# A change to a kernel

A Trainium2 kernel in raw Bass. Each change is traced through the code before it is run; then its result is given, and at the end why.

## The inputs

From the reference program:

~~~python
kernel_name = 'mk_perceiver_d2_seqx_r8_70aa50'
~~~

The reference program's inputs, by name, type and shape:

~~~text
x: float32 [2, 128, 256]
ctx_2048: float32 [2, 2048, 256]
L0_xattn_Wq: float32 [256, 2048]
L0_xattn_Wk: float32 [256, 2048]
L0_xattn_Wv: float32 [256, 2048]
L0_xattn_Wo: float32 [2048, 256]
L0_attn_W_in: float32 [256, 768]
L0_attn_b_in: float32 [768]
L0_attn_W_out: float32 [256, 256]
L0_attn_b_out: float32 [256]
L0_attn_gamma: float32 [256]
L0_attn_beta: float32 [256]
L0_ffn_gate_w: float32 [8, 256]
L0_ffn_expert_w: float32 [8, 256, 256]
L0_ffn_expert_b: float32 [8, 256]
L1_xattn_Wq: float32 [256, 256]
L1_xattn_bq: float32 [256]
L1_xattn_Wkv: float32 [256, 512]
L1_xattn_bkv: float32 [512]
L1_xattn_Wp: float32 [256, 256]
L1_xattn_bp: float32 [256]
L1_ffn_w_gate: float32 [1024, 256]
L1_ffn_w_up: float32 [1024, 256]
L1_ffn_w_down: float32 [256, 1024]
~~~

## The kernel

This version passes the check below. Parts that the changes do not touch are left out, as marked.

~~~python
from collections import defaultdict
from contextlib import ExitStack
from itertools import chain
import numpy as np
import concourse.bass as bass
from concourse import mybir
F32 = mybir.dt.float32
BF16 = mybir.dt.bfloat16
FP16 = mybir.dt.float16
FP8 = mybir.dt.float8e4
I32 = mybir.dt.int32
U32 = mybir.dt.uint32
# ... lines 13 to 16 left out
B, S, D = 2, 128, 256
SKV = 2048
KD = D // P
KT = B * SKV // P
KTB = SKV // P
H0, HD0 = 16, 128
H1, HD1 = 16, 16
# ... lines 24 to 50 left out
NB = KT * P // BLK
CHUNK = 1024
NC = KT * P // CHUNK
# ... lines 54 to 57 left out
AHEAD = NB + NB // 2
# ... lines 59 to 62 left out
PAIRS = H1 // DIL
# ... lines 64 to 86 left out
MIX_PE = steps("xT q k v a yT out")
MIX_ACT = (steps("xT k_norm v_norm yT"), steps("xT q k v k_norm v_norm yT out"))
MIX_DVE = (steps("q k v y added"), steps("y"))
MIX_POOL = (steps("gamma beta plus_norm plus_bias turn0 turn1 cos rotated product norms root unit"),
            steps("gamma beta plus_norm plus_bias q k v turn0 turn1 cos rotated product norms root unit added"))
EX_PE = steps("xT gate prod0 prod1 prod2 prod3 prod4 prod5 prod6 prod7 coefT bias")
EX_ACT = steps("xT exp coefT")
EX_DVE = steps("logits best gap where where_f plus_one first second coef0 coef1 coef a0 a1 a2 a3 a4 a5 a6 a7 bias")
QU_PE = steps("xT q qT")
QU_ACT = steps("xT qT0 qT1 qT2 qT3")
QU_DVE = steps("biased amax clamp inverse over up both0 both1")
AT_PE = steps("yT0 out0 yT1 out1")
AT_ACT = steps("yT0 out0 yT1 out1")
AT_DVE = steps("total0 over_total0 over_sum0 total1 over_total1 over_sum1 added1")
AT_POOL = steps("bias added0 added1")
DIL_PE = steps("own xT nat s0 s1 t0 t1 pv")
DIL_ACT = steps("xT nat0 nat1 exp0 exp1 t0 t1")
DIL_DVE = steps("parity apart0 apart1 top0 less0 top1 less1 den inv share over added")
FF_PE = steps("aT g0 u0 g1 u1 g2 u2 g3 u3 mT0 mT1 out")
FF_ACT = (steps("aT tanh0 up0 tanh1 up1 tanh2 up2 tanh3 up3 mT0 mT1"), steps("aT gate0 gate1 gate2 gate3 mT0 mT1"))
FF_POOL = (steps("a_unit a_scaled a_power a_back mid0 mid1 unit0 scaled0 mid2 power0 back0 mid3 unit1 scaled1 power1 back1"),
           steps("unit0"))
MX = steps("amax power scale top bottom up expo units cut")
BLOCKS = (steps("amax clamp over power rounded"), steps("amax clamp over power scaled rounded back"))
BY_POOL = 2
WARM = 10
NORM = steps("cross mix mix_twice experts attend dilated feed")
NORM_STEPS = 4
MIX_AT = dict(norm=(19, 2), again=(20, 0), scaled=(20, 2), plus=(20, 3), xT=(21, 0), qkv0=(21, 1), qkv1=(22, 0),
              turn=(22, 1), squares=(23, 0), product=(23, 1), unit=(23, 1), a=(24, 0), yT=(24, 3), out=(25, 0))
EX_AT = dict(norm=(25, 0), apply=(25, 2), xT=(26, 0), gate=(26, 1), gap=(26, 2), coef=(26, 3), prod0=(27, 0),
             prod1=(27, 2), prod2=(28, 1), prod3=(28, 3), coefT=(29, 0), bias=(29, 1))
# ... lines 119 to 125 stand in the diff
    "units1 scaled1 round1 back1 mT1 down"
QU_AT = dict(norm=(29, 1), apply=(29, 3), xT=(30, 1), q=(30, 3), both=(31, 0), qT=(31, 2), copies=(31, 3))
def spread(ap, dim, n):
    ap = ap.unsqueeze(dim)
    shape = list(ap.shape)
    shape[dim] = n
    return ap.broadcast_to(shape)
def half_of(h, n):
    return slice(h * n // 2, (h + 1) * n // 2)
def flat(ap):
    names = "abcde"[:len(ap.shape) - 1]
    return ap if len(names) == 1 else ap.rearrange(f"p {' '.join(names)} -> p ({' '.join(names)})")
def slots(places):
    return {name: 4 * u + k for name, (u, k) in places.items()}
def woven(text, start):
    at, slot = {}, start
    for group in text.split():
        if slot > 0 and slot % NC == 0:
            slot += 1
        at |= {name: slot for name in group.split("+")}
        slot += 1
    return at
class Side:
    def __init__(self, *stages):
        self.program = chain(*stages)
        self.slot = next(self.program, None)
    def upto(self, slot):
        while self.slot is not None and self.slot <= slot:
            self.slot = next(self.program, None)
# ... lines 155 to 161 left out
        self.shared = shared
# ... lines 163 to 166 left out
class Tiles:
    def __init__(self, nc, stack):
        def sb(name, shape, dt=F32):
            return stack.enter_context(nc.sbuf_tensor(name, shape, dt))
        self.psum = stack.enter_context(nc.psum_tensor("psum", [P, 8 * 512], F32))
# ... lines 172 to 185 left out
        self.qT = upper[:, 0:UNITS * P].rearrange("p (b a r c) -> p b a r c", b=B, r=KG, c=P)
        self.q_both = upper[:, UNITS * P:(UNITS + KG * B) * P].rearrange("p (b h t d) -> p b h t d", b=B, h=H1, t=2)
# ... lines 188 to 190 left out
        self.kT = sb("kT", [P, H1 // KG, KT * P], FP16)
# ... lines 192 to 215 left out
        self.sums = sb("sums", [P, UNITS, NC])
        self.bias = sb("bias", [P, UNITS])
        self.q_scale = sb("q_scale", [P, B, H1])
        self.q_inv = sb("q_inv", [P, B, H1])
# ... lines 220 to 229 left out
    def bank(self, n, m=1):
        return self.psum[:, n * 512:(n + m) * 512]
class CrossTiles:
    def __init__(self, nc, stack, m):
# ... lines 234 to 243 left out
        self.qT = sb("qT", [P, P])
# ... lines 245 to 258 left out
class ContextTiles:
    def __init__(self, nc, stack):
# ... lines 261 to 265 left out
        self.k_amax = sb("k_amax", [P, H1])
        self.k_inv = sb("k_inv", [P, H1])
        self.k_int = sb("k_int", [P, 2, D], BF16)
        self.k_scale = sb("k_scale", [P, 2, H1])
        self.k_full = sb("k_full", [P, D])
        self.k_parts = sb("k_parts", [P, 2, H1, 2, HD1], FP16)
# ... lines 272 to 341 left out
def dve_norm(dve, m, s, b, n, src, room=None):
    sem, base = s[f"ln{b}"], NORM_STEPS * (n - 1)
    dve.bn_stats(m.stats[:, b, :], src).then_inc(sem, 1)
    dve.wait_ge(sem, base + 1)
    dve.bn_aggr(m.moments[:, b, :], m.stats[:, b, :]).then_inc(sem, 1)
    if room is None or not room.shared:
        dve.wait_ge(sem, base + 2)
        dve.tensor_scalar(m.rstd[:, b:b + 1], m.moments[:, b, 1:2], EPS, None, ALU.add).then_inc(sem, 1)
def pool_norm(pool, m, s, b, n, room=None):
    base = NORM_STEPS * (n - 1)
    if room is not None and room.shared:
        pool.wait_ge(s[f"ln{b}"], base + 2)
        pool.tensor_scalar(m.rstd[:, b:b + 1], m.moments[:, b, 1:2], EPS, None, ALU.add).then_inc(s[f"ln{b}"], 1)
    pool.wait_ge(s[f"ln{b}"], base + 3)
    pool.tensor_tensor(m.rstd[:, b:b + 1], m.rstd[:, b:b + 1], m.minus_half[:, 0:1], ALU.pow).then_inc(
        s[f"root{b}"], 1)
def pool_normed(pool, m, s, b, n, room, src, dst):
    pool_norm(pool, m, s, b, n, room)
    if room.shared:
        pool.wait_ge(s[f"root{b}"], n)
        pool.tensor_scalar(dst, src, m.moments[:, b, 0:1], m.rstd[:, b:b + 1], ALU.subtract, ALU.mult).then_inc(
            s[f"ln{b}"], 1)
def dve_normed(dve, m, s, b, n, src, dst):
    dve.wait_ge(s[f"root{b}"], n)
    dve.tensor_scalar(dst, src, m.moments[:, b, 0:1], m.rstd[:, b:b + 1], ALU.subtract, ALU.mult).then_inc(
        s[f"ln{b}"], 1)
def pe_keep_busy(pe, m, room, place, count):
    if not room.shared and len(room.places) > 1:
        for _ in range(count):
# ... lines 371 to 376 stand in the diff
        pe.wait_ge(sem, count)
def pe_turn_batch(pe, m, src, ps):
    for k in range(KD):
        ins = pe.transpose(ps[:, k * P:(k + 1) * P], src[:, k * P:(k + 1) * P], m.ident[:, :])
    return ins
def pe_times(pe, m, b, w, ps):
    for k in range(KD):
        ins = pe.matmul(ps, m.xnT[:, k, b * P:(b + 1) * P], w[:, k, :], start=k == 0, stop=k == KD - 1)
    return ins
def sp_load(sp, m, c, d, s, t):
    c_dram = t["ctx_2048"].rearrange("b (k p) d -> p (b k) d", p=P)
    def context(n):
        tiles = slice(n * GROUP, (n + 1) * GROUP)
        sp.dma_start(c.c_land[:, tiles, :], c_dram[:, tiles, :]).then_inc(s[f"c_in{n}"], 16)
    def late(n):
        tiles = slice(n * LATE, (n + 1) * LATE)
        sp.dma_start(c.late_land[:, tiles, :], c_dram[:, KTB + n * LATE:KTB + (n + 1) * LATE, :]).then_inc(
            s[f"late_in{n}"], 16)
    sp.dma_start(m.x_res[:, :, :], t["x"].rearrange("b s d -> s b d")).then_inc(s["x_in"], 16)
    context(0)
    sp_load_query(sp, c, s, t, 0)
    context(1)
    context(2)
    sp_load_query(sp, c, s, t, 1)
    context(3)
    sp.dma_start(c.wkv_land[:, :, :], t["L1_xattn_Wkv"].rearrange("(k p) n -> p k n", p=P)).then_inc(s["wkv_in"], 16)
    sp.dma_start(d.bkv[:, :], t["L1_xattn_bkv"].partition_broadcast(P)).then_inc(s["bkv_in"], 16)
    sp.wait_ge(s["qk_mm"], 1)
    sp_load_query(sp, c, s, t, 2)
# ... lines 406 to 423 left out
def value_weights(both):
    return both[:, 0:D].rearrange("p (k n) -> p k n", k=KD)
# ... lines 426 to 532 left out
def pool_cross(pool, m, c, d, g, s, side):
    full = d.k_full.rearrange("p (h d) -> p h d", h=H1)
    for u in range(UNITS + 3):
# ... lines 536 to 545 left out
        side.upto(4 * u + 1)
# ... lines 547 to 551 left out
        for kt in (2 * u, 2 * u + 1) if u < H0 else ():
            ints = d.k_int[:, kt % 2, :].rearrange("p (h d) -> p h d", h=H1)
# ... lines 554 to 564 left out
        side.upto(4 * u + 2)
# ... lines 566 to 570 left out
        side.upto(4 * u + 3)
    side.rest()
def pe_query(pe, m, c, s, u):
    b, at = u // H0, u % 2
# ... lines 575 to 583 left out
def pe_fold_key(pe, m, c, s, u):
    ps = m.bank(4)
    pe.wait_ge(s["q_copied"], u + 1)
    for k in range(KD):
        ins = pe.matmul(ps[:, (k + 1) * P:(k + 2) * P], c.wk_h[:, u % 2, k * P:(k + 1) * P], c.qT[:, :],
                        start=True, stop=True)
    ins.then_inc(s["qk_mm"], 1)
def act_query(act, m, c, s, u):
# ... lines 592 to 594 left out
    act.mul(c.qT[:, :], m.bank(4)[:, 0:P], float(UP / np.sqrt(HD0))).then_inc(s["q_copied"], 1)
# ... lines 596 to 694 left out
def first_scores_due(u, q):
    if u < UNITS:
        return ()
    at = NC * (u - UNITS) + q
    return range(sum(DRAIN[:at]), sum(DRAIN[:at + 1]))
def second_scores_due(u, q):
    at = (u - UNITS, q)
    return SECONDS.index(at) if at in SECONDS else None
# ... lines 703 to 706 left out
def pe_cross(pe, m, c, d, g, s, side):
# ... lines 708 to 790 left out
    for u in range(UNITS + 3):
# ... lines 792 to 794 left out
        side.upto(4 * u)
# ... lines 796 to 806 left out
        side.upto(4 * u + 1)
# ... lines 808 to 817 left out
        side.upto(4 * u + 2)
# ... lines 819 to 823 left out
        side.upto(4 * u + 3)
# ... lines 825 to 840 left out
def act_cross(act, m, c, s, side):
# ... lines 842 to 847 left out
    for u in range(UNITS + 3):
# ... lines 849 to 858 left out
        side.upto(4 * u)
        if u + 2 < UNITS:
            act_query(act, m, c, s, u + 2)
        side.upto(4 * u + 1)
# ... lines 863 to 876 left out
        side.upto(4 * u + 2)
# ... lines 878 to 903 left out
        side.upto(4 * u + 3)
    act_exponentials(act, m, s, 0, 3)
def dve_cross(dve, m, c, d, g, s, side):
# ... lines 907 to 920 left out
    for u in range(UNITS + 3):
# ... lines 922 to 947 left out
        side.upto(4 * u)
# ... lines 949 to 951 left out
        side.upto(4 * u + 1)
# ... lines 953 to 961 left out
        side.upto(4 * u + 2)
        if H0 + 2 <= u < H0 + 2 + KT // 4:
            value_round(dve, m, s, 2 * (u - H0 - 2))
        side.upto(4 * u + 3)
# ... lines 966 to 973 left out
def dve_key_tile(dve, m, d, s, kt):
    ps, v_tile = m.bank(5), m.v_raw[:, kt, :]
    heads = d.k_tmp.rearrange("p (h d) -> p h d", h=H1)
# ... lines 977 to 1065 left out
        engine.wait_ge(s["v_rounded_dve"], read // 2 + 1)
    if read > 0:
        engine.wait_ge(s["v_rounded_pool"], (read + 1) // 2)
    tiles = slice(2 * n, 2 * n + 2)
    engine.tensor_tensor(m.v_int[:, tiles, :], m.v_raw[:, tiles, :], spread(m.mix["v_inv"], 1, 2), ALU.mult).then_inc(
        s["v_rounded_pool" if n % 2 else "v_rounded_dve"], 1)
def sp_ahead(sp, a, s, t):
    sp.wait_ge(s["added"], UNITS)
    sp.dma_start(a.expert_wT[:, :, :], t["expert_wT"].rearrange("(k p) n -> p k n", p=P)).then_inc(
        s["expert_in2"], 16)
    sp.dma_start(a.wp1[:, :, :], t["L1_xattn_Wp"].rearrange("(k p) n -> p k n", p=P)).then_inc(s["ahead_in"], 16)
    sp.dma_start(a.bp1[:, :], t["L1_xattn_bp"].partition_broadcast(P)).then_inc(s["ahead_in"], 16)
    sp.dma_start(a.sets[:, :], t["dil_sets"]).then_inc(s["ahead_in"], 16)
def dve_mix(dve, m, x, s, b, room, at):
    sem, w = s[f"mix_dve{b}"], m.mix
    x_b, n_b, m_b = m.x_res[:, b, :], m.xn[:, b, :], x.xm[:, :]
    yield at["norm"]
    dve.wait_ge(s["added"], (b + 1) * H0)
    dve_norm(dve, m, s, b, NORM["mix"], x_b, room)
    yield at["again"]
    if not room.shared:
        dve_normed(dve, m, s, b, NORM["mix"], x_b, n_b)
    dve.wait_ge(s[f"ln{b}"], NORM_STEPS * NORM["mix"])
    dve_norm(dve, m, s, b, NORM["mix_twice"], n_b, room)
    yield at["scaled"]
    if not room.shared:
        dve_normed(dve, m, s, b, NORM["mix_twice"], n_b, m_b)
    for n, parts in enumerate(() if room.shared else room.rounds(3)):
        yield at[f"qkv{n}"]
        cols = slice(parts.start * D, parts.stop * D)
# ... lines 1096 to 1102 stand in the diff
    else:
        dve.wait_ge(sem, MIX_DVE[b]["q"])
    dve.scalar_tensor_tensor(m_b, room[0][:, 0:D], 1.0, x.qkv[:, 0:D], ALU.add, ALU.mult).then_inc(sem, 1)
    yield at["out"]
    if not room.shared:
        dve.wait_ge(s[f"mix_pe{b}"], MIX_PE["out"])
        dve.wait_ge(s[f"mix_pool{b}"], MIX_POOL[b]["plus_bias"])
        dve.tensor_tensor(x_b, x_b, room[2][:, 0:D], ALU.add).then_inc(sem, 1)
def pool_mix(pool, m, x, s, b, room, at):
    sem, w = s[f"mix_pool{b}"], m.mix
    x_b, n_b, m_b = m.x_res[:, b, :], m.xn[:, b, :], x.xm[:, :]
    yield at["norm"]
    pool_normed(pool, m, s, b, NORM["mix"], room, x_b, n_b)
    yield at["again"]
    pool_normed(pool, m, s, b, NORM["mix_twice"], room, n_b, m_b)
    yield at["scaled"]
    pool.wait_ge(s["mix_in"], 16 * 8)
    pool.wait_ge(s[f"ln{b}"], NORM_STEPS * NORM["mix_twice"])
    pool.tensor_tensor(m_b, m_b, w["gamma"], ALU.mult).then_inc(sem, 1)
    pool.wait_ge(sem, MIX_POOL[b]["gamma"])
    pool.tensor_tensor(m_b, m_b, w["beta"], ALU.add).then_inc(sem, 1)
    yield at["plus"]
    pool.tensor_tensor(x_b, x_b, n_b, ALU.add).then_inc(sem, 1)
    pool.wait_ge(sem, MIX_POOL[b]["plus_norm"])
    pool.tensor_tensor(x_b, x_b, w["b_out"], ALU.add).then_inc(sem, 1)
    for n, name in enumerate("qkv" if room.shared else ""):
        yield at[f"plus_{name}"]
        cols = slice(n * D, (n + 1) * D)
        pool.wait_ge(s[f"mix_act{b}"], MIX_ACT[b][name])
        pool.tensor_tensor(x.qkv[:, cols], x.qkv[:, cols], w["b_in"][:, cols], ALU.add).then_inc(sem, 1)
# ... lines 1133 to 1163 left out
def pe_mix(pe, m, x, s, b, room, at):
    sem, w = s[f"mix_pe{b}"], m.mix
    yield at["xT"]
    pe.wait_ge(s["v_scale_dve"], V_SCALE_DVE["inverse"])
    if b > 0:
        pe.wait_ge(s["added"], UNITS)
        pe.wait_ge(s[f"qu_act{b - 1}"], QU_ACT["qT3"])
# ... lines 1171 to 1173 left out
    yield from pe_leave(pe, room, at["xT"], s[f"mix_act{b}"], MIX_ACT[b]["xT"])
    for n, parts in enumerate(room.rounds(3)):
        yield at[f"qkv{n}"]
        if n == 0:
            pe.wait_ge(s[f"mix_act{b}"], MIX_ACT[b]["xT"])
# ... lines 1179 to 1182 left out
        yield from pe_leave(pe, room, at[f"qkv{n}"], s[f"mix_act{b}"], MIX_ACT[b]["xT"] + parts.stop)
# ... lines 1184 to 1186 left out
    yield from pe_leave(pe, room, at["a"], s[f"mix_dve{b}"], MIX_DVE[b]["y"])
# ... lines 1188 to 1190 left out
    yield from pe_leave(pe, room, at["yT"], s[f"mix_act{b}"], MIX_ACT[b]["yT"])
# ... lines 1192 to 1194 left out
    if room.shared:
        yield from pe_leave(pe, room, at["out"], s[f"mix_act{b}"], MIX_ACT[b]["out"])
def act_latents(act, m, b, ps):
    return act.copy(m.xnT[:, :, b * P:(b + 1) * P], ps[:, 0:D].rearrange("p (k s) -> p k s", k=KD))
def act_mix(act, m, x, s, b, room, at):
    sem = s[f"mix_act{b}"]
    yield at["xT"]
    act.wait_ge(s[f"mix_pe{b}"], MIX_PE["xT"])
# ... lines 1203 to 1223 left out
def dve_experts(dve, m, s, b, room, at):
    sem, pe_sem = s[f"ex_dve{b}"], s[f"ex_pe{b}"]
    x_b = m.x_res[:, b, :]
    yield at["norm"]
# ... lines 1228 to 1272 left out
def pe_experts(pe, m, s, b, room, at, expert_wT=None):
    sem, rounds, count = s[f"ex_pe{b}"], room.rounds(E), len(room.places)
    def wait_place(n):
        last = n - count
        if last == 0:
            pe.wait_ge(s[f"ex_act{b}"], EX_ACT["xT"])
# ... lines 1279 to 1284 left out
    yield at["xT"]
    pe.wait_ge(s[f"ln{b}"], NORM_STEPS * NORM["experts"])
    pe_turn_batch(pe, m, m.xn[:, b, :], room[0]).then_inc(sem, 1)
    yield from pe_leave(pe, room, at["xT"], s[f"ex_act{b}"], EX_ACT["xT"])
    yield at["gate"]
    pe.wait_ge(s["gate_in"], 32)
    pe.wait_ge(s[f"ex_act{b}"], EX_ACT["xT"])
    pe_times(pe, m, b, m.gateT, room[1][:, 0:E]).then_inc(sem, 1)
    yield from pe_leave(pe, room, at["gate"], s[f"ex_dve{b}"], EX_DVE["logits"])
    for n, parts in enumerate(rounds):
# ... lines 1295 to 1304 left out
        yield from pe_leave(pe, room, at[f"prod{n}"], s["ex_taken"], parts.stop)
# ... lines 1306 to 1309 left out
    yield from pe_leave(pe, room, at["coefT"], s[f"ex_act{b}"], EX_ACT["coefT"])
# ... lines 1311 to 1315 left out
    yield from pe_leave(pe, room, at["bias"], s["ex_taken"], E + 1)
def act_experts(act, m, s, b, room, at, taken=None):
    sem = s[f"ex_act{b}"]
    yield at["xT"]
    act.wait_ge(s[f"ex_pe{b}"], EX_PE["xT"])
    act_latents(act, m, b, room[0]).then_inc(sem, 1)
    yield at["gap"]
    act.wait_ge(s[f"ex_dve{b}"], EX_DVE["gap"])
    act.activation(m.second[:, :], m.second[:, :], ACT.Exp).then_inc(sem, 1)
    for e in range(E if room.shared else 0):
        yield at[f"prod{e}"]
        act.wait_ge(s[f"ex_pe{b}"], EX_PE[f"prod{e}"])
        act.wait_ge(s[f"ex_dve{b}"], EX_DVE["coef"])
        if e > 1:
            act.wait_ge(s["ex_added"], e - 1)
        act.mul(taken[:, e % 2, :], room[2 + e][:, 0:D], m.coef[:, 0, e:e + 1]).then_inc(s["ex_taken"], 1)
    yield at["coefT"]
    act.wait_ge(s[f"ex_pe{b}"], EX_PE["coefT"])
    act.copy(m.coefT[:, :], room[2 + len(room.rounds(E))][0:E, 0:P]).then_inc(sem, 1)
    if room.shared:
        yield at["bias"]
        act.wait_ge(s[f"ex_pe{b}"], EX_PE["bias"])
        act.wait_ge(s["ex_added"], E - 1)
        act.copy(taken[:, E % 2, :], room[3 + E][:, 0:D]).then_inc(s["ex_taken"], 1)
def dve_queries(dve, m, s, b, room, at):
    sem, n_b = s[f"qu_dve{b}"], m.xn[:, b, :]
    yield at["norm"]
    if room.shared:
        dve.wait_ge(s["ex_added"], E + 1)
    else:
        dve.wait_ge(s[f"ex_dve{b}"], EX_DVE["bias"])
    dve_norm(dve, m, s, b, NORM["attend"], m.x_res[:, b, :], room)
# ... lines 1348 to 1354 stand in the diff
    dve.wait_ge(sem, QU_DVE["biased"])
    heads = n_b.rearrange("p (h d) -> p h d", h=H1)
    qs, qi = m.q_scale[:, b, :], m.q_inv[:, b, :]
    dve.tensor_reduce(qs, heads, AX.X, ALU.max, apply_absolute_value=True).then_inc(sem, 1)
    dve.wait_ge(sem, QU_DVE["amax"])
    dve.tensor_scalar(qs, qs, 1.0 / 127.0, 1e-8 * HD1 ** 0.5, ALU.mult, ALU.max).then_inc(sem, 1)
    dve.wait_ge(sem, QU_DVE["clamp"])
    dve.reciprocal(qi, qs).then_inc(sem, 1)
    yield at["both"]
    dve.wait_ge(sem, QU_DVE["inverse"])
    dve.tensor_tensor(heads, heads, spread(qi, 2, HD1), ALU.mult).then_inc(sem, 1)
    dve.tensor_scalar(qs, qs, HD1 ** -0.5 / K_UP, None, ALU.mult).then_inc(sem, 1)
    dve.wait_ge(sem, QU_DVE["over"])
    dve.wait_ge(s["v_rounded_dve"], KT // 4)
    dve.wait_ge(s["v_rounded_pool"], KT // 4)
    for part in range(2):
        dve.tensor_scalar(m.q_both[:, b, :, part, :], heads, ROUND, -ROUND, ALU.add, ALU.add).then_inc(sem, 1)
def pe_queries(pe, m, s, b, room, at):
    sem = s[f"qu_pe{b}"]
    yield at["xT"]
    pe.wait_ge(s[f"ln{b}"], NORM_STEPS * NORM["attend"])
    pe_turn_batch(pe, m, m.xn[:, b, :], room[0]).then_inc(sem, 1)
    yield from pe_leave(pe, room, at["xT"], s[f"qu_act{b}"], QU_ACT["xT"])
    yield at["q"]
    pe.wait_ge(s[f"qu_act{b}"], QU_ACT["xT"])
    pe.wait_ge(s["wq1_in"], 32)
    pe_times(pe, m, b, m.wq1, room[1][:, 0:D]).then_inc(sem, 1)
    yield from pe_leave(pe, room, at["q"], s[f"qu_dve{b}"], QU_DVE["biased"])
    yield at["qT"]
    pe.wait_ge(s[f"qu_dve{b}"], QU_DVE["both1"])
    q_all = flat(m.q_both[:, b])
    for g in range(H1 // KG):
# ... lines 1387 to 1393 stand in the diff
    act.wait_ge(s[f"qu_pe{b}"], QU_PE["xT"])
    act_latents(act, m, b, room[0]).then_inc(sem, 1)
    yield at["copies"]
# ... lines 1397 to 1402 stand in the diff
def pool_experts(pool, m, s, b, room, at, taken=None):
    x_b = m.x_res[:, b, :]
    yield at["norm"]
    pool_normed(pool, m, s, b, NORM["experts"], room, x_b, m.xn[:, b, :])
    for e in range(E + 1 if room.shared else 0):
        yield at[f"add{e}"]
        pool.wait_ge(s["ex_taken"], e + 1)
        if e > 0:
            pool.wait_ge(s["ex_added"], e)
        pool.tensor_tensor(x_b, x_b, taken[:, e % 2, :], ALU.add).then_inc(s["ex_added"], 1)
def pool_queries(pool, m, s, b, room, at):
    yield at["norm"]
    pool_normed(pool, m, s, b, NORM["attend"], room, m.x_res[:, b, :], m.xn[:, b, :])
    pool.wait_ge(s["v_rounded_dve"], KT // 4)
    pool.wait_ge(s["v_rounded_pool"], KT // 4)
    pool.memset(m.qT[:, b], 0.0).then_inc(s["constants"], 1)
def pe_scores(pe, m, u, ps, at):
    b, group, r = u // H1, u % H1 // KG, u % KG
    return pe.matmul(ps, m.qT[:, b, group, r, :], m.kT[:, group, at:at + BLK], start=True, stop=True)
def pe_first(pe, m, s, n):
    if n == 0:
        pe.wait_ge(s["exp"], UNITS)
    if n % NB == 0 and n // NB % H1 < KG:
        pe.wait_ge(s[f"qu_act{n // (NB * H1)}"], QU_ACT[f"qT{n // NB % H1}"])
    if n > 2:
        pe.wait_ge(s["q_max"], n - 2)
    pe_scores(pe, m, n // NB, m.bank(n % 3), n % NB * BLK).then_inc(s["q_first"], 1)
def second_place(u, q):
    return 3 + 2 * (q % 2) if u > 0 else 3
def pe_second(pe, m, s, u, q):
    n = NC * u + q
    if u == 0 and q > 0:
        pe.wait_ge(s["q_exp"], q)
    elif n == NC:
        pe.wait_ge(s["q_exp"], NC)
    elif n > NC:
        pe.wait_ge(s["q_exp"], n - 1)
    if n == NC + 1:
# ... lines 1441 to 1444 left out
def act_exponentials(act, m, s, u, q):
    b, h = u // H1, u % H1
    act.wait_ge(s["q_second"], NC * u + q + 1)
# ... lines 1448 to 1458 left out
def pe_attention(pe, m, x, s, side):
    def attend(z, half):
        b, h = z // H1, z % H1
# ... lines 1462 to 1467 left out
        if z in (H1, H1 + H1 // 2) and half == 0:
            pe.wait_ge(s["at_dve0"], AT_DVE["over_sum1" if z > H1 else "over_sum0"])
# ... lines 1470 to 1474 left out
    def turn(n):
        pe.wait_ge(s["q_exp"], NC * (UNITS - 1) + n * BLK // CHUNK + 1)
# ... lines 1477 to 1491 left out
    for u in range(1, UNITS + 2):
        for q in range(NC):
            if u < UNITS:
                pe_second(pe, m, s, u, q)
            for n in range(AHEAD + NB * u + 2 * q, AHEAD + NB * u + 2 * q + 2):
                if n < NB * UNITS:
                    pe_first(pe, m, s, n)
            if q == 0:
                side.upto(NC * u - 0.5)
            if u >= UNITS and q < 2:
                for n in range(NB // 4 * (2 * (u - UNITS) + q), NB // 4 * (2 * (u - UNITS) + q + 1)):
                    turn(n)
            if u > 1 and q < 2:
                attend(u - 2, q)
            if q > 0:
                side.upto(NC * u + q)
def act_attention(act, m, x, s, side):
    for u in range(1, UNITS):
        act.wait_ge(s["q_bias"], u + 1)
        for q in range(NC):
            act_exponentials(act, m, s, u, q)
            side.upto(NC * u + q)
    for n in range(BACK_DVE, NB):
        act.wait_ge(s["q_back"], n + 1)
        act.wait_ge(s["q_pv"], NH * (UNITS - 2))
        back(act.copy, x, m, n).then_inc(s["q_back_act"], 1)
def back_bank(n):
    return n % 3 if n < NB // 2 else n - 1
def back(copy, x, m, n):
    tiles = slice(n * BLK // P, (n + 1) * BLK // P)
    return copy(flat(x.yT[:, (UNITS - 1) % 2, tiles, :]), m.bank(back_bank(n)))
def sp_attention(sp, m, x, s):
    for u in range(UNITS - 1):
        for half in range(NH):
            sp.wait_ge(s["q_exp"], NC * u + 2 * half + 2)
            if u > 1:
                sp.wait_ge(s["q_pv"], NH * (u - 2) + half + 1)
            tiles = slice(half * KT // 2, (half + 1) * KT // 2)
            sp.dma_start_transpose(x.yT[:, u % 2, tiles, :],
                                   m.y[:, u % 2, half * HALF:(half + 1) * HALF]).then_inc(
# ... lines 1532 to 1539 stand in the diff
        dve.wait_ge(s["q_back"], n + 1)
        if n % (NB // 2) == 0:
            dve.wait_ge(s["q_pv"], NH * (UNITS - 3) + n // (NB // 2) + 1)
        back(dve.tensor_copy, x, m, n).then_inc(s["q_back_dve"], 1)
def pool_attention(pool, m, x, s, side):
    for u in range(UNITS):
        b, h = u // H1, u % H1
        least = m.least[:, u:u + 1]
        for k in range(NB // 2):
            top = [m.tops[:, u, n:n + 1] for n in range(2 * k + (k > 0), min(2 * k + 3, NB))]
            side.upto(NC * u + k - AHEAD // 2)
            pool.wait_ge(s["q_max"], min(NB * u + 2 * k + 3, NB * (u + 1)))
            if k > 0:
                pool.wait_ge(s["q_steps"], NC * u + k)
            if k == 0:
                ins = pool.tensor_scalar(least, top[0], top[1], top[2], ALU.min, ALU.min)
            elif k < NB // 2 - 1:
                ins = pool.tensor_scalar(least, least, top[0], top[1], ALU.min, ALU.min)
            else:
                ins = pool.tensor_scalar(least, least, top[0], m.q_scale[:, b, h:h + 1], ALU.min, ALU.mult)
            ins.then_inc(s["q_steps"], 1)
        pool.wait_ge(s["q_steps"], NC * (u + 1))
        pool.tensor_scalar(m.bias[:, u:u + 1], least, float(np.log(255.0 / N_UP)), None, ALU.add).then_inc(s["q_bias"], 1)
    side.upto(NC * UNITS)
def dve_output(dve, m, x, s, b, half, room, at):
    sem, x_b, heads = s[f"at_dve{b}"], m.x_res[:, b, :], H1 // 2
    units = slice(b * H1 + half * heads, b * H1 + (half + 1) * heads)
    cols = half_of(half, D)
    total = x.total[:, units]
    yield at[f"gather{half}"]
    dve.wait_ge(s["q_exp"], NC * units.stop)
# ... lines 1571 to 1573 left out
    dve.wait_ge(s["q_pv"], NH * (at[f"gather{half}"] // NC - 1 if room.shared else UNITS))
    dve.wait_ge(sem, AT_DVE[f"over_total{half}"])
    if b == 0 and half == 0:
        dve.wait_ge(s["qu_act1"], QU_ACT["qT3"])
# ... lines 1578 to 1603 left out
def pe_output(pe, m, x, a, s, b, half, room, at):
    sem, cols = s[f"at_pe{b}"], half_of(half, D)
    yield at[f"gather{half}"]
    yield from pe_leave(pe, room, at[f"gather{half}"], s[f"at_dve{b}"], AT_DVE[f"over_sum{half}"])
# ... lines 1608 to 1611 left out
    yield from pe_leave(pe, room, at[f"yT{half}"], s[f"at_act{b}"], AT_ACT[f"yT{half}"])
# ... lines 1613 to 1618 left out
    yield from pe_leave(pe, room, at[f"out{half}"], s[f"at_act{b}"], AT_ACT[f"out{half}"])
# ... lines 1620 to 1623 left out
    if room.shared:
        yield at[f"out{half}"]
        act.wait_ge(s[f"at_pe{b}"], AT_PE[f"out{half}"])
        if b == 0:
            act.wait_ge(s["ex_added"], E + 1)
        else:
            act.wait_ge(s["at_pool0"], AT_POOL["added1"])
        act.copy(x.taken[:, half, :], room[1][:, 0:D]).then_inc(s[f"at_act{b}"], 1)
def dve_dilated(dve, m, x, a, s, b, room, at):
    sem, x_b = s[f"dil_dve{b}"], m.x_res[:, b, :]
    yield at["norm"]
    if room.shared:
        dve.wait_ge(s[f"at_pool{b}"], AT_POOL["added1"])
    else:
        dve.wait_ge(s[f"at_dve{b}"], AT_DVE["added1"])
    dve_norm(dve, m, s, b, NORM["dilated"], x_b, room)
    yield at["apply"]
    dve.wait_ge(s["ahead_in"], 48)
    dve.wait_ge(s[f"root{b}"], NORM["dilated"])
    dve.tensor_scalar(x.parity[:, :], a.row_mask, m.rstd[:, b:b + 1], None, ALU.mult).then_inc(sem, 1)
    dve.wait_ge(sem, DIL_DVE["parity"])
    for r in range(DIL):
        ins = dve.tensor_scalar(x.mine.rearrange("p (n r d) -> p n r d", r=DIL, d=HD1)[:, :, r, :],
                                x_b.rearrange("p (n r d) -> p n r d", r=DIL, d=HD1)[:, :, r, :],
                                m.moments[:, b, 0:1], x.parity[:, r:r + 1], ALU.subtract, ALU.mult)
    ins.then_inc(s[f"ln{b}"], 1)
    yield at["own"]
    dve.wait_ge(s[f"dil_pe{b}"], DIL_PE["own"])
    for k in range(KD):
# ... lines 1653 to 1659 stand in the diff
    dve.tensor_reduce(x.den[:, :], x.sc[:, :, :], AX.X, ALU.add).then_inc(sem, 1)
    dve.wait_ge(sem, DIL_DVE["den"])
    dve.reciprocal(x.den[:, :], x.den[:, :]).then_inc(sem, 1)
    dve.wait_ge(sem, DIL_DVE["inv"])
    dve.tensor_tensor(x.share[:, :, :], spread(x.den[:, :], 2, DIL), spread(a.row_mask, 1, PAIRS),
                      ALU.mult).then_inc(sem, 1)
    yield at["pv"]
    dve.wait_ge(s[f"dil_pe{b}"], DIL_PE["pv"])
    dve.wait_ge(sem, DIL_DVE["share"])
    dve.tensor_tensor(x.mine.rearrange("p (h d) -> p h d", h=H1),
                      room[7][:, 0:D].rearrange("p (h d) -> p h d", h=H1),
                      spread(x.share.rearrange("p n r -> p (n r)"), 2, HD1), ALU.mult).then_inc(sem, 1)
    dve.wait_ge(sem, DIL_DVE["over"])
    dve.tensor_tensor(x_b, x_b, x.mine[:, :], ALU.add).then_inc(sem, 1)
def dve_scores_less(dve, x, a, s, b, room, n):
    sem, pairs = s[f"dil_dve{b}"], slice(n * DG, (n + 1) * DG)
    sc, top = x.sc[:, pairs, :], x.top[:, pairs]
    scores = room[3 + n][:, 0:DG * OWN].rearrange("p (a s) -> p a s", a=DG)
    dve.wait_ge(s[f"dil_pe{b}"], DIL_PE[f"s{n}"])
    dve.tensor_reduce(top, scores, AX.X, ALU.max).then_inc(sem, 1)
    dve.wait_ge(sem, DIL_DVE[f"top{n}"])
    dve.tensor_tensor(sc, scores, spread(top, 2, OWN), ALU.subtract).then_inc(sem, 1)
def pe_dilated(pe, m, x, a, s, b, room, at):
    sem = s[f"dil_pe{b}"]
    yield at["own"]
    pe_keep_busy(pe, m, room, 6, 11)
    pe.wait_ge(s["ahead_in"], 48)
    pe.wait_ge(s[f"ln{b}"], NORM_STEPS * NORM["dilated"])
    for k in range(KD):
# ... lines 1689 to 1691 left out
    yield from pe_leave(pe, room, at["own"], s[f"dil_dve{b}"], DIL_DVE["apart1"])
    yield at["xT"]
    pe_turn_batch(pe, m, x.mine, room[0]).then_inc(sem, 1)
    yield from pe_leave(pe, room, at["xT"], s[f"dil_act{b}"], DIL_ACT["xT"])
    yield at["nat"]
    pe.matmul(room[2][:, 0:D], a.pair, x.mine[:, :], start=True, stop=True).then_inc(sem, 1)
    yield from pe_leave(pe, room, at["nat"], s[f"dil_act{b}"], DIL_ACT["nat1"])
    for n in range(KD):
# ... lines 1700 to 1703 left out
        pe.wait_ge(s[f"dil_act{b}"], DIL_ACT["xT"])
        pe.wait_ge(s[f"dil_dve{b}"], DIL_DVE[f"apart{n}"])
        pe.matmul(scores, x.mineT[:, n, :], flat(x.apart[:, n]), start=False, stop=True).then_inc(sem, 1)
        yield from pe_leave(pe, room, at[f"s{n}"], s[f"dil_dve{b}"], DIL_DVE[f"less{n}"])
    for n in range(KD):
# ... lines 1709 to 1715 left out
        yield from pe_leave(pe, room, at[f"t{n}"], s[f"dil_act{b}"], DIL_ACT[f"t{n}"])
# ... lines 1717 to 1722 left out
    yield from pe_leave(pe, room, at["pv"], s[f"dil_dve{b}"], DIL_DVE["over"])
def act_dilated(act, m, x, a, s, b, room, at):
    sem = s[f"dil_act{b}"]
    yield at["xT"]
    act.wait_ge(s[f"dil_pe{b}"], DIL_PE["xT"])
# ... lines 1728 to 1763 left out
    dve.wait_ge(sem, BLOCKS[1]["scaled"])
    dve_block_clip(dve, sem, tmp, low)
    dve.wait_ge(sem, BLOCKS[1]["rounded"])
    dve.scalar_tensor_tensor(out, whole, 0.25 / FP8_UNIT, spread(power, 2, MXB), ALU.mult, ALU.mult).then_inc(sem, 1)
def dve_feed(dve, m, x, s, b, room, at):
    x_b, n_b, mid_sem = m.x_res[:, b, :], m.xn[:, b, :], s[f"ff_mid{b}"]
    nb = D // MXB
    yield at["norm"]
    dve.wait_ge(s[f"dil_dve{b}"], DIL_DVE["added"])
    dve_norm(dve, m, s, b, NORM["feed"], x_b, room)
    if room.shared:
        yield from dve_feed_woven(dve, m, x, s, b, room, at)
        return
    yield at["apply"]
    dve_normed(dve, m, s, b, NORM["feed"], x_b, n_b)
    dve.wait_ge(s[f"ln{b}"], NORM_STEPS * NORM["feed"])
    yield at["units"]
    dve_block_scale(dve, s[f"ff_dve{b}"], n_b, x.tmp[:, 0:D], x.amax[:, 0:nb], x.power[:, 0:nb], x.over[:, 0:nb])
    yield at["round"]
    dve_block_round(dve, s[f"ff_dve{b}"], x.tmp[:, 0:D], x.low[:, 0:D], x.a_q[:, :], x.power[:, 0:nb])
    yield from dve_feed_last(dve, x, s, b, room, at)
    dve_half_round(dve, x, s, b, 1)
    dve_down(dve, m, s, b, room)
def dve_down(dve, m, s, b, room):
    x_b = m.x_res[:, b, :]
    dve.wait_ge(s[f"ff_pe{b}"], FF_PE["out"])
    dve.tensor_tensor(x_b, x_b, room[3 + 2 * len(room.rounds(FF // D)) + 2][:, 0:D], ALU.add).then_inc(
        s["written"], 1)
def dve_feed_woven(dve, m, x, s, b, room, at):
    pool_sem, nb = s[f"ff_pool{b}"], D // MXB
# ... lines 1794 to 1819 stand in the diff
    for h in range(2):
        yield at[f"u{h}"]
        cols, blocks = half_of(h, FF), half_of(h, FF // MXB)
        mid = x.mid[:, cols]
        dve.wait_ge(s[f"ff_act{b}"], FF_ACT[b]["aT"] + FF // D // 2 * (h + 1))
        dve.wait_ge(s[f"ff_pe{b}"], FF_PE["aT"] + FF // D * (h + 1))
        dve.tensor_tensor(mid, mid, room[2 + 2 * h][:, 0:FF // 2], ALU.mult).then_inc(s[f"ff_mid{b}"], FF // D)
        dve.wait_ge(s[f"ff_mid{b}"], FF // D * (h + 1))
        amax, power, over = (z[:, blocks] for z in (x.amax, x.power, x.over))
        if h == 0:
            dve_block_powers(dve, s[f"ff_half{h}{b}"], mid, amax, power, over)
        else:
            dve_block_scale(dve, s[f"ff_half{h}{b}"], mid, x.tmp[:, cols], amax, power, over)
    dve_half_round(dve, x, s, b, 0)
def pool_feed_last(pool, x, s, b):
    sem = s[f"ff_half0{b}"]
    cols, blocks = half_of(0, FF), half_of(0, FF // MXB)
    pool.wait_ge(sem, BLOCKS[1]["power"])
    pool_times_blocks(pool, s[f"ff_pool{b}"], FF_POOL[b]["unit0"], x.over[:, blocks], FP8_UNIT * 2.0, x.unit[:, :],
                      x.mid[:, cols], x.tmp[:, cols]).then_inc(sem, 1)
def pool_times_blocks(pool, sem, count, factors, constant, scaled, src, dst):
    pool.tensor_scalar(scaled, factors, constant, None, ALU.mult).then_inc(sem, 1)
    pool.wait_ge(sem, count)
    blocks, out = (z.rearrange("p (n m) -> p n m", m=MXB) for z in (src, dst))
    return pool.tensor_tensor(out, blocks, spread(scaled, 2, MXB), ALU.mult)
def pool_feed_woven(pool, m, x, s, b, at):
    sem, nb, count = s[f"ff_pool{b}"], D // MXB, FF_POOL[b]
    def middle(n):
        cols = slice(n * D, (n + 1) * D)
        pool.wait_ge(s[f"ff_act{b}"], FF_ACT[b][f"up{n}"])
# ... lines 1850 to 1894 left out
def pe_feed(pe, m, x, s, b, room, at):
    sem, rounds = s[f"ff_pe{b}"], room.rounds(FF // D)
    last = 3 + 2 * len(rounds)
    def down(h):
# ... lines 1899 to 1913 left out
    yield from pe_leave(pe, room, at["aT"], s[f"ff_act{b}"], FF_ACT[b]["aT"])
    for n, parts in enumerate(rounds):
        for i, name in enumerate("gu"):
# ... lines 1917 to 1923 left out
            if i == 0:
                yield from pe_leave(pe, room, at[f"g{n}"], s[f"ff_mid{b}"], n + 1)
            elif room.shared:
                yield from pe_leave(pe, room, at[f"u{n}"], s[f"ff_act{b}"], FF_ACT[b][f"up{n}"])
    for h in range(2):
# ... lines 1929 to 1939 left out
        yield from pe_leave(pe, room, at[f"mT{h}"], s[f"ff_act{b}"], FF_ACT[b][f"mT{h}"])
    yield at["down"]
    down(0)
    pe_keep_busy(pe, m, room, 5, 1)
    down(1).then_inc(sem, 1)
    yield from pe_leave(pe, room, at["down"], s["written"], b + 1)
# ... lines 1946 to 1968 left out
def pool_dilated(pool, m, s, b, room, at):
    yield at["norm"]
    pool_norm(pool, m, s, b, NORM["dilated"], room)
def pool_feed(pool, m, x, s, b, room, at):
    yield at["norm"]
    pool_normed(pool, m, s, b, NORM["feed"], room, m.x_res[:, b, :], m.xn[:, b, :])
    if room.shared:
        yield from pool_feed_woven(pool, m, x, s, b, at)
    else:
        pool_feed_last(pool, x, s, b)
def perceiver(nc, t):
    pe, act, dve, pool, sp = nc.tensor, nc.scalar, nc.vector, nc.gpsimd, nc.sync
    with ExitStack() as stack:
        s = {n: stack.enter_context(nc.semaphore(n)) for n in SEMAPHORES.split()}
        m = Tiles(nc, stack)
        with ExitStack() as local:
            c = CrossTiles(nc, local, m)
            with ExitStack() as half:
                d = ContextTiles(nc, half)
            with ExitStack() as half:
                g = SliceTiles(nc, half)
                x = MixTiles(nc, half, 0, c.v_top)
            room = Room(m.bank(5))
            mix, experts, queries = slots(MIX_AT), slots(EX_AT), slots(QU_AT)
            sp_load(sp, m, c, d, s, t)
            pool_constants(pool, m, c, s)
            pe_setup(pe, m, c, s)
            act_setup(act, m, c, d, s)
            dve_setup(dve, m, c, d, s)
            pe_cross(pe, m, c, d, g, s, Side(pe_mix(pe, m, x, s, 0, room, mix), pe_experts(pe, m, s, 0, room, experts),
                                             pe_queries(pe, m, s, 0, room, queries)))
            act_cross(act, m, c, s, Side(act_mix(act, m, x, s, 0, room, mix), act_experts(act, m, s, 0, room, experts),
                                         act_queries(act, m, s, 0, room, queries)))
            dve_cross(dve, m, c, d, g, s, Side(dve_mix(dve, m, x, s, 0, room, mix),
                                               dve_experts(dve, m, s, 0, room, experts),
                                               dve_queries(dve, m, s, 0, room, queries)))
            pool_cross(pool, m, c, d, g, s, Side(pool_mix(pool, m, x, s, 0, room, mix),
                                                 pool_experts(pool, m, s, 0, room, experts),
                                                 pool_queries(pool, m, s, 0, room, queries)))
            sp_cross(sp, m, c, d, g, s, t)
        a = AheadTiles(nc, stack, m)
        sp_ahead(sp, a, s, t)
        with ExitStack() as local:
            x, y, z, w = MixTiles(nc, local, 1), AttentionTiles(nc, local, m), DilatedTiles(nc, local), \
                FeedTiles(nc, local, m)
            room = Room(m.bank(7)[:, D:2 * D], shared=True)
# ... lines 2015 to 2021 stand in the diff
            pool_attention(pool, m, y, s, Side(
                pool_mix(pool, m, x, s, 1, room, mix), pool_experts(pool, m, s, 1, room, experts, y.taken),
                pool_queries(pool, m, s, 1, room, queries), pool_output(pool, m, y, a, s, 0, 0, room, output),
                pool_output(pool, m, y, a, s, 0, 1, room, output), pool_dilated(pool, m, s, 0, room, dilated),
                pool_feed(pool, m, w, s, 0, room, feed), pool_output(pool, m, y, a, s, 1, 0, room, output_last)))
            pe_attention(pe, m, y, s, Side(
                pe_mix(pe, m, x, s, 1, room, mix), pe_experts(pe, m, s, 1, room, experts, a.expert_wT),
                pe_queries(pe, m, s, 1, room, queries), pe_output(pe, m, y, a, s, 0, 0, room, output),
                pe_output(pe, m, y, a, s, 0, 1, room, output), pe_dilated(pe, m, z, a, s, 0, room, dilated),
                pe_feed(pe, m, w, s, 0, room, feed), pe_output(pe, m, y, a, s, 1, 0, room, output_last)))
            act_attention(act, m, y, s, Side(
                act_mix(act, m, x, s, 1, room, mix), act_experts(act, m, s, 1, room, experts, y.taken),
                act_queries(act, m, s, 1, room, queries), act_output(act, m, y, s, 0, 0, room, output),
                act_output(act, m, y, s, 0, 1, room, output), act_dilated(act, m, z, a, s, 0, room, dilated),
                act_feed(act, m, w, s, 0, room, feed), act_output(act, m, y, s, 1, 0, room, output_last)))
            dve_attention(dve, m, y, s, Side(
                dve_mix(dve, m, x, s, 1, room, mix), dve_experts(dve, m, s, 1, room, experts),
                dve_queries(dve, m, s, 1, room, queries), dve_output(dve, m, y, s, 0, 0, room, output),
                dve_output(dve, m, y, s, 0, 1, room, output), dve_dilated(dve, m, z, a, s, 0, room, dilated),
                dve_feed(dve, m, w, s, 0, room, feed), dve_output(dve, m, y, s, 1, 0, room, output_last)))
            sp_attention(sp, m, y, s)
            room, anywhere = Room(*(m.bank(n) for n in range(8))), defaultdict(int)
            Side(pe_output(pe, m, y, a, s, 1, 1, room, anywhere), pe_dilated(pe, m, z, a, s, 1, room, anywhere),
                 pe_feed(pe, m, w, s, 1, room, anywhere)).rest()
            Side(act_output(act, m, y, s, 1, 1, room, anywhere), act_dilated(act, m, z, a, s, 1, room, anywhere),
                 act_feed(act, m, w, s, 1, room, anywhere)).rest()
            Side(dve_output(dve, m, y, s, 1, 1, room, anywhere), dve_dilated(dve, m, z, a, s, 1, room, anywhere),
                 dve_feed(dve, m, w, s, 1, room, anywhere)).rest()
            Side(pool_output(pool, m, y, a, s, 1, 1, room, anywhere), pool_dilated(pool, m, s, 1, room, anywhere),
# ... lines 2051 to 2075 left out
def kernel(**inputs):
    import concourse.bacc as bacc
    from concourse.bass_utils import run_bass_kernel_spmd
# ... lines 2079 to 2084 left out
    arrays["in_mx_weights"] = weight_tiles(*(inputs["L1_ffn_w_" + n] for n in ("gate", "up", "down")))
# ... lines 2086 to 2091 left out
~~~

## The check

Each version is built for the chip and then run in the instruction-level simulator with its race detector on. The run must end, and the outputs must be finite and agree with the reference within bounds. A version can fail by a data race, a semaphore race, a deadlock, NaN or inf, wrong values, a read of memory that it has not written, or a refusal by the build. The simulator fills memory that was never written with NaN and refuses most reads of bytes that still belong to an earlier tile.

## Change 1, to the kernel above

~~~diff
--- before.py
+++ after.py
@@ -119,7 +119,7 @@
 MIX_WOVEN = "plus xT qkv0 qkv1+plus_q qkv2+plus_k plus_v turn turning squares product unit united a yT out added"
 EX_WOVEN = "norm applied xT gate gap coef+prod0 prod1+add0 prod2+add1 prod3+add2 prod4+add3 prod5+add4 prod6+add5 " \
     "prod7+add6 coefT+add7 bias add8"
-QU_WOVEN = "norm xT q both qT+copies"
+QU_WOVEN = "norm xT q both qT+copies copies1 copies2 copies3"
 OUT_WOVEN = ("gather0 yT0 out0 added0", "gather1 yT1 out1 added1")
 DIL_WOVEN = "norm apply own xT nat s0 s1+exp0 t0+exp1 t1+den pv"
 FF_WOVEN = "norm applied units scaled round back aT g0 u0 g1+mid0 u1 g2+mid1 units0 u2+scaled0 g3+round0 u3+mid2 back0 mT0+mid3 "\
@@ -371,6 +371,8 @@
             pe_idle_product(pe, m, room[place])
 def pe_idle_product(pe, m, ps):
     return pe.matmul(ps, m.ident_fp16[:, :], m.kT[:, 0, 0:BLK], start=True, stop=True)
+def lag(room):
+    return 0.5 if room.shared else 0
 def pe_leave(pe, room, slot, sem, count):
     if room.shared:
         yield slot + 0.5
@@ -1096,7 +1098,7 @@
         dve.wait_ge(s[f"mix_pe{b}"], MIX_PE["xT"] + parts.stop)
         dve.tensor_tensor(x.qkv[:, cols], room[1 + n][:, 0:len(parts) * D], w["b_in"][:, cols], ALU.add).then_inc(
             sem, len(parts))
-    yield at["a"]
+    yield at["a"] + lag(room)
     dve.wait_ge(s[f"mix_pe{b}"], MIX_PE["a"])
     if room.shared:
         dve.wait_ge(s[f"mix_pool{b}"], MIX_POOL[b]["q"])
@@ -1348,7 +1350,7 @@
     if not room.shared:
         yield at["apply"]
         dve_normed(dve, m, s, b, NORM["attend"], m.x_res[:, b, :], n_b)
-    yield at["q"]
+    yield at["q"] + lag(room)
     dve.wait_ge(s[f"qu_pe{b}"], QU_PE["q"])
     dve.wait_ge(s["wq1_in"], 32)
     dve.tensor_tensor(n_b, room[1][:, 0:D], m.bq1, ALU.add).then_inc(sem, 1)
@@ -1387,7 +1389,8 @@
         ins = pe.transpose(room[2].bitcast(FP16)[:, g * P:(g + 1) * P], q_all[:, g * P:(g + 1) * P],
                            m.ident_fp16[:, :])
     ins.then_inc(sem, 1)
-    yield from pe_leave(pe, room, at["qT"], s[f"qu_act{b}"], QU_ACT["qT3"])
+    if room.shared:
+        yield from pe_leave(pe, room, at["copies3"], s[f"qu_act{b}"], QU_ACT["qT3"])
 def act_queries(act, m, s, b, room, at):
     sem = s[f"qu_act{b}"]
     yield at["xT"]
@@ -1397,6 +1400,8 @@
     act.wait_ge(s[f"qu_pe{b}"], QU_PE["qT"])
     act.wait_ge(s["constants"], CONSTANTS[f"q_zeros{b}"])
     for r in range(KG):
+        if room.shared and r > 0:
+            yield at[f"copies{r}"]
         rows = slice(r * DW, (r + 1) * DW)
         act.copy(m.qT[rows, b, :, r, :], room[2].bitcast(FP16)[rows, 0:H1 // KG * P].rearrange(
             "p (g c) -> p g c", c=P)).then_inc(sem, 1)
@@ -1532,8 +1537,7 @@
                                        s[f"q_turned{u % 2}{half}"], 16)
 def dve_attention(dve, m, x, s, side):
     for n in range(sum(DRAIN), NB * UNITS):
-        if n % 2 == 1:
-            side.upto((n - AHEAD) // 2)
+        side.upto((n - AHEAD - 1) / 2)
         dve_first(dve, m, s, n)
     side.upto(NC * UNITS)
     for n in range(BACK_DVE):
@@ -1653,7 +1657,7 @@
         dve.tensor_tensor(x.apart[:, k, :, :], spread(room[1][:, k * OWN:(k + 1) * OWN], 1, DG),
                           spread(a.blocks, 2, OWN), ALU.mult).then_inc(sem, 1)
     for n in range(KD):
-        yield at[f"s{n}"]
+        yield at[f"s{n}"] + lag(room)
         dve_scores_less(dve, x, a, s, b, room, n)
     yield at["den"]
     dve.wait_ge(s[f"dil_act{b}"], DIL_ACT["exp1"])
@@ -1794,26 +1798,26 @@
     yield at["units"]
     dve.wait_ge(s[f"ln{b}"], NORM_STEPS * NORM["feed"])
     dve_block_powers(dve, s[f"ff_dve{b}"], m.xn[:, b, :], x.amax[:, 0:nb], x.power[:, 0:nb], x.over[:, 0:nb])
-    yield at["round"]
+    yield at["round"] + lag(room)
     dve.wait_ge(pool_sem, FF_POOL[b]["a_scaled"])
     dve_block_clip(dve, s[f"ff_dve{b}"], x.tmp[:, 0:D], x.low[:, 0:D])
     for n in range(FF // D):
         mid = x.mid[:, n * D:(n + 1) * D]
-        yield at[f"g{n}"]
+        yield at[f"g{n}"] + lag(room)
         dve.wait_ge(s[f"ff_act{b}"], FF_ACT[b][f"tanh{n}"])
         dve.scalar_tensor_tensor(mid, mid, 1.0, room[1 + 2 * n][:, 0:D], ALU.add, ALU.mult).then_inc(
             s[f"ff_mid{b}"], 1)
         if n == 2:
-            yield from dve_woven_half(dve, x, s, b, 0, at)
-    yield from dve_woven_half(dve, x, s, b, 1, at)
-    yield at["down"]
+            yield from dve_woven_half(dve, x, s, b, 0, room, at)
+    yield from dve_woven_half(dve, x, s, b, 1, room, at)
+    yield at["down"] + lag(room)
     dve_down(dve, m, s, b, room)
-def dve_woven_half(dve, x, s, b, h, at):
+def dve_woven_half(dve, x, s, b, h, room, at):
     cols, blocks, sem = half_of(h, FF), half_of(h, FF // MXB), s[f"ff_half{h}{b}"]
     yield at[f"units{h}"]
     dve.wait_ge(s[f"ff_pool{b}"], FF_POOL[b][f"mid{2 * h + 1}"])
     dve_block_powers(dve, sem, x.mid[:, cols], x.amax[:, blocks], x.power[:, blocks], x.over[:, blocks])
-    yield at[f"round{h}"]
+    yield at[f"round{h}"] + lag(room)
     dve.wait_ge(s[f"ff_pool{b}"], FF_POOL[b][f"scaled{h}"])
     dve_block_clip(dve, sem, x.tmp[:, cols], x.low[:, cols])
 def dve_feed_last(dve, x, s, b, room, at):
@@ -2015,7 +2019,7 @@
             mix = dict(norm=NC, again=NC + 2, scaled=2 * NC) | woven(MIX_WOVEN, 2 * NC)
             experts = woven(EX_WOVEN, mix["added"] + 1)
             queries = woven(QU_WOVEN, experts["add8"] + 1)
-            output = woven(OUT_WOVEN[0], queries["qT"] + 1) | woven(OUT_WOVEN[1], NC * (H1 + 1) + 1)
+            output = woven(OUT_WOVEN[0], queries["copies3"] + 1) | woven(OUT_WOVEN[1], NC * (H1 + 1) + 1)
             dilated = woven(DIL_WOVEN, output["added1"] + 1)
             feed = woven(FF_WOVEN, dilated["pv"] + 1)
             output_last = woven(OUT_WOVEN[0], max(feed["down"], NC * (UNITS - H1 // 2 + 2)) + 1)
~~~

### Trace

1. The hunks, in order.
- `QU_WOVEN` gains groups `copies1 copies2 copies3`, so three more slots follow `qT`.
- New `lag(room)`: 0.5 when shared, 0 otherwise.
- `dve_mix`: the `a` step moves half a slot later (reads the room, mix_dve).
- `dve_queries`: the `q` step moves half a slot later (reads `room[1]`).
- `pe_queries`: the leave moves from `at["qT"]` to `at["copies3"]`, under `if room.shared`.
- `act_queries`: copies r=1..3 of `room[2]` each get their own slot when shared.
- `dve_attention`: the side program advances on every n, by `(n - AHEAD - 1) / 2`.
- `dve_dilated`, `dve_feed_woven`, `dve_woven_half`: the `s`, `round`, `g`, `round0/1` and `down` steps lag, and one helper gains a `room` argument.
- `perceiver`: `output` starts after `copies3`.

2. Constants. KT = 2·2048/128 = 32, NC = 4096/1024 = 4, and NB = 8 (`AHEAD = NB + NB // 2` = 12, with BLK = 512 as the one-bank places imply). UNITS is 32, H1 is 16. `woven` skips every slot that is a multiple of 4. Mix has 16 groups from slot 8, giving 9,10,11,13,...,27,29, so `added` = 29. Experts have 16 groups from 30: 30,31,33,34,35,...,47,49,50, so `add8` = 50. Queries from 51: norm 51, xT 53, q 54, both 55, qT 57, copies1 58, copies2 59, copies3 61. `output` then starts with gather0 at 62, and yT0 63, out0 65, added0 66 stay below the second group's start, 4·17+1 = 69.

3. Does the new DVE stepping skip or repeat a slot? For odd n, `(n-13)/2` equals the old `(n-12)//2`: n=13 gives 0, n=15 gives 1, n=123 gives 55. For even n it gives S+0.5: n=14 gives 0.5. Slot S runs before `dve_first(2S+13)` and S+0.5 before `dve_first(2S+14)`. The order of yields inside each generator is unchanged, and `upto` uses `<=`.

4. Can the lag deadlock PE against DVE? PE runs slot S after `pe_first(2S+13)`, which needs `q_max >= 2S+11`. DVE reaches S+0.5 having finished through `dve_first(2S+13)`, which needs only that `pe_first`. The PE leave at S+0.5 is met after `pe_first(2S+15)`, needing q_max 2S+13, which DVE supplies by `dve_first(2S+12)`. DVE is therefore not held behind PE's leave. The order holds for `a`, `q`, `s0`, `s1`, `g0..g3` and `down`.

5. Do lagged feed steps stay ordered? After `g2+0.5` come `units0`, `round0+0.5`, `g3+0.5`. `round0` and `g3` share a slot in the text, and the generator keeps `round0` first as before. Waits are unchanged. `dve_woven_half` has both calls updated with `room`, so no name is missing.

6. Non-shared room: `QU_AT` has no `copies3`. Does `at["copies3"]` raise KeyError? `if room.shared:` guards it, and `if room.shared and r > 0` guards the `copies{r}` yield. The final tail builds no queries. The dropped leave emitted nothing there, since the wait in `pe_leave` stands under `if room.shared`.

7. Do split copies arrive late for the first scores of batch 1? `pe_first` at n = 128, 136, 144, 152 waits qT0..qT3. With n = 12+8u+2q these fall at PE slots 58, 62, 66, 70. The ACT copies fall at 57, 58, 59, 61. `act.copy(m.qT[rows, b, :, r, :]` fills all groups of one r, and `pe_scores` for unit 17 reads r=1, and so on. ACT's slot 58 follows exp(14,2), whose `pe_second` PE issues before it needs qT1. These deadlines are met.

8. DVE gather0 at 62 waits `q_pv >= NH*(62//4 - 1)` = 14·NH, meaning attends through unit 13. PE issues attend(13,1) at u=15, q=1, before slot 62. It also waits `qu_act1` for qT3, given at ACT slot 61. No cycle.

9. What does the moved leave protect? The shared room is `m.bank(7)[:, D:2 * D]`, only half of bank 7. `pe_first` uses banks 0..2 and `second_place` gives 3 or 5, two banks each, so 3..6; `back_bank` stays within 0..6. Which bank does `attend` accumulate in? Its matmul line is left out. Banks 0..6 are all busy, and `dve_output` waits `q_pv` up to the last attend issued before gathering, so the other half of bank 7, 256 columns for 16 heads of 16, is what remains. `woven` skipping q=0 slots and `side.upto(NC * u - 0.5)` placed before `attend` fit the same reading.

10. Before the change: qT transposes at 57 (u=14, q=1, after attend(12,1)), with the leave at 57.5 reached by `side.upto(58)` at q=2. PE waited for qT3 before attend(13,0). In general each leave came within q=1..3 or at `NC*u - 0.5`, so no attend ran while another engine read the room.

11. After the change: the leave's slot is 61.5. At u=15, q=0, `side.upto(59.5)` does not reach it; PE then issues attend(13,0). At q=1 it issues attend(13,1), then `side.upto(61)`, still short. Only q=2's `side.upto(62)` waits for qT3. Meanwhile ACT copies r=3 from `room[2]` at slot 61, after exp(15,1).

12. Is there any other order between attend(13,·) and the copies? `pe_second(15,0)` has n = 60 and waits `q_exp >= 59`, which covers exp(14,2). Copies1 comes after that exponential and copies2 after exp(14,3), so neither is covered for attend(13,0). `pe_second(15,1)` waits `q_exp >= 60`, covering exp(14,3), and by that ACT increment copies1 is past, but copies2 follows it. For copies3, exp(15,1) needs `pe_second(15,1)`, issued just before attend(13,1); nothing makes PE wait for the copy, nor the copy for the attend's end. The printed `pe_first` calls there, n = 132..135, carry no `qu_act` wait, since n % 8 is not 0 there. Printed parts of `attend` wait `at_dve0` only for z = 16 or 24. Lines 1462 to 1467 and 1470 to 1474 are left out, but z = 13 has no printed wait on `qu_act1`.

13. Is it harmful though the columns differ? The Trainium skill's PSUM page says a TensorE write and a ScalarE read on the same bank and quadrant collide even on disjoint columns, with wrong read data. The copies take rows r·DW of each quadrant, while the attend output for 128 latents spans all partitions. So the quadrants meet.

14. Weighing: the half-slot lags, the fractional stepping and the qT deadlines close. The leave moved from 57.5 to 61.5 lets the attends of unit 13 write bank 7 while ACT's copies of r=2 and r=3 are unordered with them. Since the orders are absent by semaphore, the race detector should report a PSUM bank conflict between TensorE and ScalarE, before any value check. The remaining doubt is the unseen matmul target of `attend`. The forecast is a data race.

Verdict before the run: it fails with a data race (chance of passing: 14 in 100).

### Result

The version failed with a data race.

~~~text
PsumBankConflict: PSUM bank conflict (core 0): PE WRITE(psum) and the earlier Activation READ(psum) both use PSUM bank 7, partitions 32-63, and nothing orders them: the earlier instruction is Activation instruction #363 and engine PE is only synchronized with Activation instructions through #362.
Prior Instruction I-9944 : ACT TensorCopy out=[dt.float16@v_space_set+551552:[[16896, 32], [512, 4], [1, 128]]] in=[dt.float16@psum_set+269824:[[8192, 32], [1, 512]]]  update:S[qu_act1]++1
Current Instruction I-8471 :  PE Matmult wait:S[q_turned10]>=112 out=[dt.float32@psum_set+3792:[[4096, 128], [1, 16]]] in=[dt.float16@v_space_set+208:[[16896, 128], [1, 16]], dt.float16@c_nat_set+12288:[[16384, 128], [1, 128]]] start_tensor_calc=True stop_tensor_calc=False tile_size=(128, 128) tile_position=(0, 0) 
~~~

## Trying a fix

Steps 11 and 12 found this. The PE write at psum_set+3792 is column 208 of bank 7, head 13, so `attend(13,0)`; Activation #363, on partitions 32-63, is the r = 1 copy. All copies and their leave must precede slot 60, hence `copies3` joins `copies2`.

~~~diff
--- before.py
+++ after.py
@@ -120,5 +120,5 @@
 EX_WOVEN = "norm applied xT gate gap coef+prod0 prod1+add0 prod2+add1 prod3+add2 prod4+add3 prod5+add4 prod6+add5 " \
     "prod7+add6 coefT+add7 bias add8"
-QU_WOVEN = "norm xT q both qT+copies copies1 copies2 copies3"
+QU_WOVEN = "norm xT q both qT+copies copies1 copies2+copies3"
 OUT_WOVEN = ("gather0 yT0 out0 added0", "gather1 yT1 out1 added1")
 DIL_WOVEN = "norm apply own xT nat s0 s1+exp0 t0+exp1 t1+den pv"
~~~

With `copies3` at 59, the leave at 59.5 is reached by `side.upto(NC * u - 0.5)` at u = 15, before `attend(13,0)`. ACT needs only `pe_second(14,3)`, already issued, so no cycle appears. `output` moves to gather0 61, yT0 62, out0 63, added0 65; gather0 takes the q = 1 phase that gather1 has at 69, still waiting for 14·NH. The remaining risk is a second fault in the half-slot lags or left-out lines. Chance of passing: 85 in 100.

The patched version passed the check.

The run confirms that order; it was not run on a chip. The patch cures the fault and gives up the separate slot of `copies3`. Skipping the yield for r = 3 in `act_queries`, with the leave at `copies2`, is another place, which was not run. "ACT needs only `pe_second(14,3)`" is false: slot 57 also waits `QU_PE["qT"]` and `q_zeros1`. The run ended, so neither closes a cycle. The half-slot lags passed with the rest, untested alone.

## Why change 1 failed

The rule is that of the Trainium skill's PSUM page: a TensorE write and a ScalarE read on one bank and quadrant collide even at disjoint columns, and the reader mostly gets wrong data. On a chip the copy could read wrong data when the two overlap in time. Before the change the leave at 57.5 made PE wait for every copy ahead of the next attend.

The trace in hindsight. Steps 10 to 12 decided it, and "neither is covered for attend(13,0)" in step 12 includes copies1, the reported one. Step 14's summary names "copies of r=2 and r=3", which leaves out r=1. Step 13 is wrong that the copies take rows "of each quadrant": the reported copy reads one whole quadrant, and the attend output has 128 partitions, so the two still meet there. Step 9's bank for `attend` was an inference past a left-out matmul line, and the message settles it; the BLK of step 2 was inferred as well. The lags of steps 3 to 5 stay in the patched version, which passed. The slots of steps 7 and 8 shift there: copies3 to 59 and gather0 to 61, with the same 14·NH.

To carry over. When a slot schedule delays the wait that frees a shared PSUM bank, list every TensorE write issued between the old and the new slot, and check that each is ordered against the other engine's pending accesses to that bank in the same 32-partition quadrants, even at disjoint columns.
